# A change to a kernel

A Trainium2 kernel in raw Bass for eight cores. Each change is traced through the code before it is run; then its result is given, and at the end why.

## The inputs

From the reference program:

~~~python
kernel_name = 'mk_macaron_d1_jaxref_1024_b04e4e'
def setup_inputs(seed: int = 0):
    np.random.seed(seed)
    _w = jnp.asarray
    def _L0_attn_setup():
        import jax, jax.numpy as jnp
        import numpy as np
        B, S, D = (2, 2048, 1024)
        H = 16
        K = 21
        HD = D // H
        def _tisa_bias(amplitudes, sharpness, offsets, seq_len):
            rel = jnp.arange(-(seq_len - 1), seq_len, dtype=jnp.float32)
            d = rel[None, None, :] - offsets[:, :, None]
            scores = amplitudes[:, :, None] * jnp.exp(-jnp.abs(sharpness)[:, :, None] * d * d)
            scores = scores.sum(axis=1)
            idx = jnp.arange(seq_len)
            rel_idx = idx[None, :] - idx[:, None] + (seq_len - 1)
            return scores[:, rel_idx]
        key = jax.random.key(seed)
        ks = jax.random.split(key, 7)
        x = jax.random.normal(ks[0], (B, S, D), dtype=jnp.float32)
        w_in = jax.random.normal(ks[1], (D, 3 * D), dtype=jnp.float32) * (1.0 / np.sqrt(D))
        w_gate = jax.random.normal(ks[2], (D, 2 * D), dtype=jnp.float32) * (1.0 / np.sqrt(D))
        b_gate = jnp.zeros((2 * D,), dtype=jnp.float32)
        amplitudes = jax.random.normal(ks[3], (H, K), dtype=jnp.float32) * 0.1
        sharpness = jax.random.uniform(ks[4], (H, K), dtype=jnp.float32, minval=0.05, maxval=0.3)
        max_fv, min_fv = (S // 2, 5)
        offsets = jax.random.uniform(ks[5], (H, K), dtype=jnp.float32, minval=-float(max_fv), maxval=float(max_fv))
        return {'x': x, 'w_in': w_in, 'w_gate': w_gate, 'b_gate': b_gate, 'amplitudes': amplitudes, 'sharpness': sharpness, 'offsets': offsets}
    _L0_attn_in = _L0_attn_setup()
    def _L0_ffn_setup():
        import jax, jax.numpy as jnp
        import numpy as np
        HIDDEN = 1024
        N_ROUTED = 16
        N_SHARED = 2
        TOP_K = 2
        MID_R = HIDDEN // 4
        MID_S = HIDDEN // 2
        key = jax.random.key(seed)
        ks = jax.random.split(key, 8)
        s = 0.02
        return {'x': jax.random.normal(ks[0], (2, 1024, HIDDEN), dtype=jnp.float32), 'router_w': jax.random.normal(ks[1], (HIDDEN, N_ROUTED), dtype=jnp.float32) * s, 'wg_r': jax.random.normal(ks[2], (N_ROUTED, HIDDEN, MID_R), dtype=jnp.float32) * s, 'wu_r': jax.random.normal(ks[3], (N_ROUTED, HIDDEN, MID_R), dtype=jnp.float32) * s, 'wd_r': jax.random.normal(ks[4], (N_ROUTED, MID_R, HIDDEN), dtype=jnp.float32) * s, 'wg_s': jax.random.normal(ks[5], (N_SHARED, HIDDEN, MID_S), dtype=jnp.float32) * s, 'wu_s': jax.random.normal(ks[6], (N_SHARED, HIDDEN, MID_S), dtype=jnp.float32) * s, 'wd_s': jax.random.normal(ks[7], (N_SHARED, MID_S, HIDDEN), dtype=jnp.float32) * s}
    _L0_ffn_in = _L0_ffn_setup()
    _d = {
        "L0_attn_x": _L0_attn_in["x"],
        "L0_attn_w_in": _L0_attn_in["w_in"],
        "L0_attn_w_gate": _L0_attn_in["w_gate"],
        "L0_attn_b_gate": _L0_attn_in["b_gate"],
        "L0_attn_amplitudes": _L0_attn_in["amplitudes"],
        "L0_attn_sharpness": _L0_attn_in["sharpness"],
        "L0_attn_offsets": _L0_attn_in["offsets"],
        "L0_ffn_router_w": _L0_ffn_in["router_w"],
        "L0_ffn_wg_r": _L0_ffn_in["wg_r"],
        "L0_ffn_wu_r": _L0_ffn_in["wu_r"],
        "L0_ffn_wd_r": _L0_ffn_in["wd_r"],
        "L0_ffn_wg_s": _L0_ffn_in["wg_s"],
        "L0_ffn_wu_s": _L0_ffn_in["wu_s"],
        "L0_ffn_wd_s": _L0_ffn_in["wd_s"],
    }
    _x0 = _d["L0_attn_x"]
    _d["L0_attn_x"] = jax.random.normal(jax.random.fold_in(jax.random.key(seed), 1), (8, 2048, 1024), dtype=_x0.dtype)
    del _x0
    return _d
~~~

## The kernel

This version passes the check below. Parts that the changes do not touch are left out, as marked.

~~~python
from contextlib import ExitStack
import numpy as np
import ml_dtypes
import concourse.bass as bass
import concourse.mybir as mybir
from concourse.bass_utils import run_bass_kernel_spmd
F32 = mybir.dt.float32
BF16 = mybir.dt.bfloat16
F16 = mybir.dt.float16
AF = mybir.ActivationFunctionType
ALU = mybir.AluOpType
AXX = mybir.AxisListType.X
S, DM, H, HD = 2048, 1024, 16, 64
NT, NDCH = S // 128, DM // 128
NE, NSH, MIDR, MIDS = 16, 2, 256, 512
TB, NTB = 512, S // 512
NU = NE + 2 * NSH
TAB = 2 * S - 1
NGRP = 8
NBLK = 47
NRING = 3
NXR = 5
EW = 4096
RP = 2048
# ... lines 25 to 34 left out
ENGS = ("tensor", "vector", "scalar", "sync", "gpsimd")
class Ph:
# ... lines 37 to 39 left out
    def wait(self, eng, ev):
        if ev is not None:
            self.items[eng].append(("w", ev))
    def waits(self, eng, evs):
        for ev in evs:
            self.wait(eng, ev)
    def op(self, eng, fn, inc=None, amt=1):
        ev = None
# ... lines 48 to 52 left out
    def dma(self, eng, out, in_, inc, slow=False):
        return self.op(eng, lambda h, o=out, i=in_, s=slow: h.dma_start(
            out=o, in_=i, allow_slow_non_contiguous=s), inc=inc, amt=16)
    def drain(self, eng):
        self.items[eng].append(("o", lambda h: h.drain(), None, 1))
    def emit(self):
        with self.nc.Block() as block:
            for eng in ENGS:
# ... lines 61 to 63 left out
                def run(h, items=items):
                    waited = {}
                    pending = {}
                    def flush():
                        for sname in sorted(pending):
                            v = pending[sname]
                            if waited.get(sname, -1) < v:
# ... lines 71 to 99 left out
def _ap(t, off, dims):
    return bass.AP(t, int(off), [[int(a), int(b)] for a, b in dims])
def build_nc():
# ... lines 103 to 109 left out
    wr_pk = nc.dram_tensor("wr_pk", [NE, 128, WRC], F32, kind="ExternalInput")
    ws_pk = nc.dram_tensor("ws_pk", [NSH, 128, WSC], F32, kind="ExternalInput")
    cf_d = nc.dram_tensor("cf", [128, CFN], F32, kind="ExternalInput")
    cb_d = nc.dram_tensor("cb", [128, 256], BF16, kind="ExternalInput")
    identb_d = nc.dram_tensor("identb", [128, 128], BF16, kind="ExternalInput")
    idf32_d = nc.dram_tensor("idf32", [128, 128], F32, kind="ExternalInput")
    onesf_d = nc.dram_tensor("onesf", [128, 128], F32, kind="ExternalInput")
# ... lines 117 to 125 left out
    h_d = nc.dram_tensor("h_scr", [S, DM], BF16)
# ... lines 127 to 132 left out
    names += [f"dh{i}" for i in range(7)]
    names += [f"{k}{i}" for k in ("drl", "dxx", "do") for i in range(4)]
    names += [f"dp{i}_{j}" for i in range(NRING) for j in range(2)]
# ... lines 136 to 141 left out
    with ExitStack() as octx:
        sems = {n: octx.enter_context(nc.semaphore(n)) for n in cnt}
        def SB(ctx, name, shape, dt):
            return ctx.enter_context(nc.sbuf_tensor(name, shape, dt))
# ... lines 146 to 158 stand in the diff
            return ("v", cnt["v"])
        def sev():
            return ("s", cnt["s"])
        def blanket(ph):
            for e in ENGS:
# ... lines 164 to 166 left out
        def ffn_phase(tag):
            with ExitStack() as ctx:
                ph = Ph(nc, sems, cnt)
                blanket(ph)
                first = tag == 0
# ... lines 172 to 181 stand in the diff
                hst = [htb[:, i * DM: i * DM + DM] for i in range(4)]
                hst += [xrb[:, i * DM: i * DM + DM] for i in range(3)]
                xr = [xrb[:, i * DM: i * DM + DM] for i in range(NXR)]
                xTb = sb("xT", 2 * DM, BF16)
                cmp = xTb
                xT = [xTb[:, i * DM: i * DM + DM] for i in range(2)]
                htf = htb[:, :].bitcast(F32)
                yst = [htf[:, i * DM: i * DM + DM] for i in range(2)]
                gs = sb("gs", 2 * TB, BF16)
# ... lines 191 to 194 left out
                hT = blk[:, 4 * MIDR: 6 * MIDR]
                cf = sb("cf", CFN, F32)
                cb = sb("cb", 256, BF16)
                stats = sb("st", NT * 12, F32)
                mv = sb("mv", NT * 2, F32)
# ... lines 200 to 206 stand in the diff
                wk = sb("wk", 256, F32)
                mb = sb("mb", 256, BF16)
                scA = blkf[:, 0:384]
                scB = blkf[:, 384:768]
# ... lines 211 to 224 left out
                pX = PS(ctx, f"f{tag}_pX", [128, DM], BF16)
                pG = PS(ctx, f"f{tag}_pG", [128, 512], F32)
                pY = PS(ctx, f"f{tag}_pY", [128, DM], F32)
                pS = [PS(ctx, f"f{tag}_pS{i}", [128, DM], F32) for i in range(2)]
                pH = pG[:, 0:128].bitcast(BF16)
                def V(fn, *evs):
                    for e in evs:
                        ph.wait("vector", e)
                    return ph.op("vector", fn, inc="v")
                def A(fn, *evs):
                    for e in evs:
                        ph.wait("scalar", e)
                    return ph.op("scalar", fn, inc="s")
                def T(fn, last=True):
                    return ph.op("tensor", fn, inc="t" if last else None)
                x_in_ev = [None] * 4
                ev_tab_out = None
                st_done = {}
                def group_stats(q4):
                    for t in range(q4 * 4, q4 * 4 + 4):
                        for hh in range(2):
                            ev = V(lambda h, t=t, hh=hh: h.bn_stats(
                                out=stats[:, t * 12 + hh * 6: t * 12 + hh * 6 + 6],
                                in_=xt[:, t * DM + hh * 512: t * DM + hh * 512 + 512]),
                                x_in_ev[q4])
                    return ev
                ev_tab_mm = None
                if first:
# ... lines 253 to 308 left out
                    for ch in range(4):
# ... lines 310 to 312 left out
                        for jg in range(3):
                            q = slot[4 + nq % 2]
                            ev = A(lambda h, q=q, ch=ch, jg=jg, n=n: h.activation(
                                out=q[:, 0:n], in_=slot[ch][:, 0:n], func=AF.Square,
                                bias=cpr[:, 6 + jg: 7 + jg]),
                                ev_rel[ch], ev_cp, ev_q[nq % 2])
                            ev = A(lambda h, q=q, jg=jg, n=n: h.activation(
                                out=q[:, 0:n], in_=q[:, 0:n], func=AF.Exp,
                                scale=cpr[:, 3 + jg: 4 + jg]), ev)
# ... lines 322 to 337 left out
                        for i in range(2):
                            m = min(512, n - 512 * i)
                            ph.wait("tensor", ev_pe[i])
                            ev = T(lambda h, i=i, m=m, ac=ac: h.matmul(
                                pS[i][0:16, 0:m], reduc, ac[:, 512 * i: 512 * i + m],
                                start=True, stop=True))
                            t_exp.append((ch, i, m, ev))
                        ev_ac[ch % 2] = ev_tab_mm = ev
                        if ch % 2:
                            st_done[ch // 2] = group_stats(ch // 2)
                    for args in t_exp:
                        table_exp(*args)
                    ph.waits("sync", ev_pe)
                    ev_tab_out = ph.dma("sync", etab_d[:, :], etab16[0:16, 0:TAB], "det")
                ev_cf = [ph.dma("sync", cf[:, :], cf_d[:, :], "dx"),
                         ph.dma("sync", cb[:, :], cb_d[:, :], "dx")]
                if first:
                    src_s, src_r, qw = ws_pk, wr_pk, "gpsimd"
# ... lines 356 to 361 stand in the diff
                    return (ph.dma(qw, wsg[:, :], src_s[n, :, 0: 2 * NDCH * MIDS],
                                   f"dsg{tag}"),
                            ph.dma(qw, wsd[:, :], src_s[n, :, 2 * NDCH * MIDS: WSC],
                                   f"dsd{tag}"))
                ws_ev = {0: load_shared(0, [x_in_ev[1]])}
                ph.wait(qw, ev_tab_mm)
                ev_pre = []
                for i in range(NRING):
                    for k in range(3):
                        ev = ph.dma(qw, ring[k][:, i * RP: (i + 1) * RP],
# ... lines 372 to 448 stand in the diff
                        gus = [("gu", n, tb, mc) for mc in range(4)]
                        units += gus[:1]
                        if (n, tb) != (0, 0):
                            pn, pt_ = (n, tb - 1) if tb else (n - 1, NTB - 1)
# ... lines 453 to 463 left out
                x_ev = [None] * NT
                def next_address():
                    if addr_q:
                        ph.op("tensor", addr_q.pop(0))
                def unit_parts():
                    i = uat[0]
                    uat[0] += 1
                    kind, n, tb, k = units[i]
                    sl = i % 2
                    ps = pS[sl]
                    pb = (n * NTB + tb) % 2
                    if kind == "gu":
                        def part0():
                            ph.wait("tensor", s_free[sl])
                            ph.wait("tensor", ws_ev[n][0])
                            for c in range(NDCH):
# ... lines 480 to 486 stand in the diff
                            p_ev[("g", i)] = A(lambda h: h.activation(
                                out=gs[:, sl * TB: sl * TB + TB],
                                in_=ps[:, 0:512], func=AF.Silu), ev, gs_free[sl])
                        def part1():
                            for c in range(NDCH):
# ... lines 492 to 498 stand in the diff
                            gu_last[n] = p_ev[("u", i)] = ev
                        def fin():
                            ev = p_ev[("u", i)]
                            ev = V(lambda h: h.tensor_tensor(
                                out=pbuf[:, (pb * 4 + k) * TB: (pb * 4 + k) * TB + TB],
                                in0=ps[:, 512:1024], in1=gs[:, sl * TB: sl * TB + TB],
                                op=ALU.mult), ev, p_ev[("g", i)],
                                dd_ev.get((n * NTB + tb - 2, 3), ev_tab_out))
                            s_free[sl] = gs_free[sl] = ev
                            p_ev[(n, tb, k)] = ev
                            if (n, tb, k) == (0, NTB - 1, 3):
                                ph.wait(qw, gu_last[0])
                                ws_ev[1] = [ph.dma(
                                    qw, wsg[:, :], src_s[1, :, 0: 2 * NDCH * MIDS],
                                    f"dsg{tag}")]
                    else:
                        tile = tb * 4 + k
                        def half(hv):
                            if hv == 0:
                                ph.wait("tensor", s_free[sl])
                                ph.wait("tensor", ws_ev[n][1])
                                ph.wait("tensor", p_ev[(n, tb, 3)])
                            for mc in range(4):
                                ev = T(lambda h, mc=mc: h.matmul(
# ... lines 523 to 533 left out
                        def fin():
                            ev = dd_ev[(n * NTB + tb, k)]
                            s_free[sl] = V(lambda h: h.scalar_tensor_tensor(
                                out=xt[:, tile * DM: tile * DM + DM], in0=ps[:, :],
                                scalar=0.5, in1=xt[:, tile * DM: tile * DM + DM],
                                op0=ALU.mult, op1=ALU.add), ev, x_ev[tile])
                            x_ev[tile] = s_free[sl]
                            if (n, tb, k) == (0, NTB - 1, 3):
                                ph.wait(qw, ev)
                                ws_ev[1].append(ph.dma(
                                    qw, wsd[:, :], src_s[1, :, 2 * NDCH * MIDS: WSC],
                                    f"dsd{tag}"))
                    return part0, part1, fin, ucost[kind]
                def unit():
                    a0, a1, a2, _ = unit_parts()
                    a0()
                    a1()
                    a2()
                ahead = []
                def unit_begin():
                    a0, a1, a2, _ = unit_parts()
                    a0()
                    a1()
                    ahead.append(a2)
                def unit_end():
                    ahead.pop(0)()
                def bc(t, off, dims):
                    return _ap(t, off, [(t.shape[1], 128)] + dims)
# ... lines 562 to 568 stand in the diff
                        out=sm[:, col * 16: col * 16 + 16],
                        in_=bc(src, 0, TE), axis=AXX), ev)
                    ev = V(lambda h: h.tensor_tensor(
                        out=bc(wk, 0, TE), in0=bc(src, 0, TE),
                        in1=bc(sm, col * 16, per_t), op=ALU.is_equal), ev)
                    ev = V(lambda h: h.tensor_tensor(
                        out=bc(wk, 0, TE), in0=bc(wk, 0, TE),
                        in1=bc(cf, CF_REV, per_e), op=ALU.mult), ev, *ev_cf)
# ... lines 577 to 583 left out
                ev_o1 = top(lg, oh1, 0, ev)
                ev = V(lambda h: h.scalar_tensor_tensor(
                    out=lg2[:, :], in0=oh1[:, :], scalar=-1e30, in1=lg[:, :],
                    op0=ALU.mult, op1=ALU.add), ev_o1)
                ev_o2 = top(lg2, oh2, 1, ev)
                ev_mb = V(lambda h: h.tensor_tensor(
                    out=mb[:, :], in0=oh1[:, :], in1=oh2[:, :], op=ALU.add), ev_o2)
# ... lines 591 to 595 left out
                ph.wait("tensor", ev_hf)
# ... lines 597 to 790 left out
                def gather(b):
                    ph.wait("gpsimd", ev_idx)
                    ph.wait("gpsimd", tr_ev.get(b - NXR))
# ... lines 794 to 798 left out
                def transp(b):
                    ph.wait("tensor", xg_ev[b])
                    ph.wait("tensor", xT_ev.get(b - 1, ev_hf))
# ... lines 802 to 809 left out
                def wstep(b):
                    for e in ev_tab:
                        ph.wait(qw, e)
                    ph.wait(qw, d_ev[b - 1])
# ... lines 814 to 839 left out
                def block_g(b):
# ... lines 841 to 843 left out
                    ph.waits("tensor", st_ev.get(b - 2, []))
                    ph.wait("tensor", hc_ev.get(b - 1, ev_pgfree[0]))
# ... lines 846 to 870 left out
                def block_d(b):
                    k = b % 2
                    ph.wait("tensor", hc_ev[b])
                    ph.wait("tensor", yc_ev.get(b - 1, ev_sl))
                    for hv in range(2):
                        for m in range(2):
                            ev = T(lambda h, hv=hv, m=m: h.matmul(
# ... lines 878 to 881 left out
                                last=(m == 1 and hv == 1))
# ... lines 883 to 900 left out
                for b in range(NBLK):
# ... lines 902 to 908 left out
                    while uat[0] < len(units) and budget >= ucost[units[uat[0]][0]] / 2:
                        budget -= ucost[units[uat[0]][0]]
                        a0, a1, a2, _ = unit_parts()
# ... lines 912 to 933 left out
                def cgather(j):
                    t, k = j // 2, j % 2
                    ph.wait("gpsimd", cd_ev.get(j - 8))
# ... lines 937 to 953 left out
                for u in range(rest):
                    unit()
                    goal = max(0, (u - 1) * 24 // rest) if u + 1 < rest else 32
                    while done < goal:
# ... lines 958 to 961 left out
                if not first:
                    for t in range(NT):
                        ph.wait("sync", x_ev[t])
                        if t % 4 == 3:
                            ev = ph.dma(
                                "sync",
                                _ap(out_d, (t - 3) * 128 * DM,
                                    [(DM, 128), (128 * DM, 4), (1, DM)]),
                                _ap(xt, (t - 3) * DM,
                                    [(NT * DM, 128), (DM, 4), (1, DM)]), f"do{t // 4}")
                            out_ev.append(ev)
                    ph.waits("sync", out_ev)
                    ph.op("sync", lambda h: h.nop())
                ph.emit()
        def attn_phase():
            with ExitStack() as ctx:
                ph = Ph(nc, sems, cnt)
                blanket(ph)
# ... lines 980 to 986 stand in the diff
                wpart = [sb(f"w{k}", NDCH * 128, BF16) for k in range(3)]
                pexp = sb("pexp", 2 * 1024, BF16)
                pt = sb("pt", 4 * 1024, BF16)
                num_sb = sb("num", 512, F32)
# ... lines 991 to 999 left out
                on32 = sb("on", 32, BF16)
                stats = sb("st", NT * 12, F32)
                mv = sb("mv", NT * 2, F32)
                vtmp = sb("vt_", NT, F32)
                rstd = sb("rs", NT, F32)
                negmr = sb("nm", NT, F32)
                htb = [pt[:, i * DM: i * DM + DM] for i in range(4)]
                p_s = PS(ctx, "at_ps", [128, 2 * 1024], F32)
                p_n = PS(ctx, "at_pn", [128, 512], F32)
                p_d = PS(ctx, "at_pd", [128, 512], F32)
                p_f = PS(ctx, "at_pf", [128, 2 * 512], F32)
                def V(fn, *evs):
                    ph.waits("vector", evs)
                    return ph.op("vector", fn, inc="v")
                def A(fn, *evs):
                    ph.waits("scalar", evs)
                    return ph.op("scalar", fn, inc="s")
                def G(fn, *evs):
                    ph.waits("gpsimd", evs)
                    return ph.op("gpsimd", fn, inc="g")
                def T(fn, last=True):
                    return ph.op("tensor", fn, inc="t" if last else None)
                def D(eng, out, in_, inc, *evs):
                    ph.waits(eng, evs)
# ... lines 1024 to 1058 left out
                ln_free = [None] * 4
                tr_ev = {}
                hf_ev = {}
                for q4 in range(4):
                    ts = range(q4 * 4, q4 * 4 + 4)
# ... lines 1064 to 1068 left out
                    for t in ts:
                        ev_mv = V(lambda h, t=t: h.bn_aggr(
                            out=mv[:, t * 2: t * 2 + 2],
                            in_=stats[:, t * 12: t * 12 + 12]), ev)
                    c4 = slice(q4 * 4, q4 * 4 + 4)
# ... lines 1074 to 1079 left out
                    ev_rs = A(lambda h, c4=c4: h.activation(
                        out=rstd[:, c4], in_=vtmp[:, c4], func=AF.Sqrt), ev)
                    ev_nm = V(lambda h, q4=q4, c4=c4: h.scalar_tensor_tensor(
# ... lines 1083 to 1086 left out
                    for t in ts:
                        ev_ap = A(lambda h, t=t: h.activation(
                            out=htb[t % 4], in_=xt[:, t * DM: t * DM + DM],
                            func=AF.Identity, bias=negmr[:, t: t + 1],
                            scale=rstd[:, t: t + 1]), ev_nm, ev_rs, tr_ev.get(t - 4))
                        ph.wait("tensor", ev_ap)
                        ph.wait("tensor", ln_free[t % 4])
                        pl = p_s[:, (t % 4) * 512: (t % 4) * 512 + 512].bitcast(BF16)
# ... lines 1095 to 1121 left out
                def project(g, part, tch):
                    st = {}
                    def piece(i):
                        if i == 0:
# ... lines 1126 to 1129 left out
                            for t in range(4):
                                ph.wait("tensor", hf_ev[tch * 4 + t])
                        b = st["b"]
                        if part < 2:
                            for c in (2 * i, 2 * i + 1):
                                ev = T(lambda h, c=c: h.matmul(
# ... lines 1136 to 1139 left out
                                    last=c == NDCH - 1)
                        else:
                            t = tch * 4 + i
                            for c in range(NDCH):
                                ev = T(lambda h, c=c: h.matmul(
# ... lines 1145 to 1148 left out
                                    last=c == NDCH - 1)
# ... lines 1150 to 1153 left out
                    def evac():
# ... lines 1155 to 1176 left out
                        if tch == 3 and part < 2:
# ... lines 1178 to 1180 left out
                            ph.wait("sync", sc_last.get(g - 2))
# ... lines 1182 to 1199 left out
                def norms(g):
# ... lines 1201 to 1256 left out
                    def evac3():
# ... lines 1258 to 1260 left out
                        last = [ev, None]
# ... lines 1262 to 1306 left out
                NS = NGRP * 64
                exp_ev = {}
                mul_ev = {}
                blk_ev = {}
                copy_ev = [None, None]
# ... lines 1312 to 1317 left out
                def scores(s):
                    g, qg, c2, hd = step_of(s)
                    o = kqv(g)
                    base, mb = hd * 64, 64 - hd * 64
                    ph.wait("tensor", exp_ev.get(s - 2))
# ... lines 1323 to 1328 left out
                    if s < 2:
                        for t in range(4):
                            ph.wait("tensor", ln_free[t])
# ... lines 1332 to 1348 left out
                def multiply(s):
                    g, qg, c2, hd = step_of(s)
# ... lines 1351 to 1362 left out
                def pv_num(k):
# ... lines 1364 to 1366 left out
                    if c2 == 0:
                        ph.wait("tensor", copy_ev[0])
                        ph.wait("tensor", v_ev[g])
                    for j in range(2):
                        for hd in range(2):
                            vo = (g % 2) * S + (2 * c2 + j) * 128 + hd * 64
                            po = ((2 * k + hd) % 4) * 1024 + j * 512
                            ev = T(lambda h, hd=hd, vo=vo, po=po, j=j: h.matmul(
# ... lines 1375 to 1377 left out
                                last=(j == 1 and hd == 1))
                    return ev
                def pv_den(k):
                    g, qg, c2, _ = step_of(2 * k)
                    if c2 == 0:
                        ph.wait("tensor", copy_ev[1])
                        if k == 0:
                            ph.wait("tensor", ev_on)
                    for j in range(2):
                        for hd in range(2):
                            po = ((2 * k + hd) % 4) * 1024 + j * 512
                            r = 32 * (2 * j + hd)
                            ev = T(lambda h, po=po, r=r: h.matmul(
                                p_d[r: r + 32, :], on32[:, :], pt[:, po: po + 512],
                                start=(c2 == 0), stop=(c2 == 7)),
                                last=(j == 1 and hd == 1))
                    blk_ev[k] = ev
                    pv_last[g] = ev
                def finish(k, s):
# ... lines 1397 to 1432 left out
                    def scale():
# ... lines 1434 to 1443 left out
                while s < NS + 6 + 15:
# ... lines 1445 to 1458 left out
                    if s >= 4 and k < NS // 2:
                        first = k % 8 == 0
# ... lines 1461 to 1488 left out
                    if s == NS - 64:
                        wg_ev = []
                        for c in range(NDCH):
                            wg_ev.append(D(
                                "gpsimd", hf[:, c * S: c * S + S],
                                w_gate[c * 128: c * 128 + 128, :], "dwg",
                                *[w_used[p] for p in range(3)]))
                        bias = kq[:, 0: 2 * 2 * DM].bitcast(F32)
                        ev_bias = D("sync", bias[:, :],
                                    _ap(b_gate, 0, [(0, 128), (1, 2 * DM)]), "dx",
                                    sc_last[NGRP - 2])
                    s += 1
                while pieces:
# ... lines 1502 to 1505 left out
                g_free = [exp_ev[NS - 2], exp_ev[NS - 1], f_free[0]]
                ph.wait("tensor", f_free[1])
                for e in wg_ev:
                    ph.wait("tensor", e)
                ph.wait("vector", sc_last[NGRP - 1])
                ph.wait("vector", ev_bias)
# ... lines 1512 to 1517 stand in the diff
                        p2 = it % 2
                        ph.wait("tensor", g_free[it % 3])
                        if hv == 0 and t % 4 == 3:
                            for g in range(NGRP):
                                ph.wait("tensor", af_ev[(g, 3 - t // 4)])
                        for part in (1, 0):
                            for c in range(NDCH):
                                ev = T(lambda h, c=c, part=part, t=t, hv=hv,
                                       pb=pb: h.matmul(
                                    pb[:, part * 512: part * 512 + 512],
                                    af[:, c * S + t * 128: c * S + t * 128 + 128],
                                    hf[:, c * S + part * DM + hv * 512:
                                       c * S + part * DM + hv * 512 + 512],
                                    start=(c == 0), stop=(c == NDCH - 1)),
                                    last=c == NDCH - 1)
# ... lines 1533 to 1535 left out
                        a2 = gt[:, p2 * 1024: p2 * 1024 + 512]
                        s2 = sg[:, p2 * 512: p2 * 512 + 512]
                        ev_g = V(lambda h, pb=pb, hv=hv, g2=g2: h.tensor_tensor(
                            out=g2, in0=pb[:, 512:1024],
                            in1=bias[:, DM + hv * 512: DM + hv * 512 + 512],
                            op=ALU.add), ev_g, sg_ev[p2])
                        sg_ev[p2] = A(lambda h, s2=s2, g2=g2: h.activation(
                            out=s2, in_=g2, func=AF.Sigmoid), ev_g, am_ev.get(it - 2),
                            mul_ev[NS - 1])
                        ev_a = V(lambda h, pb=pb, hv=hv, a2=a2: h.tensor_tensor(
                            out=a2, in0=pb[:, 0:512],
                            in1=bias[:, hv * 512: hv * 512 + 512], op=ALU.add), ev,
                            am_ev.get(it - 2))
                        g_free[it % 3] = ev_a
# ... lines 1550 to 1562 stand in the diff
_CACHE = {}
def _consts():
    if "c" not in _CACHE:
        rel = (np.arange(TAB, dtype=np.float32) - (S - 1))
        ind2 = np.zeros((128, 2), dtype=ml_dtypes.bfloat16)
# ... lines 1568 to 1581 left out
        cf[:, CF_K3:CF_K3 + 5] = NRING * np.arange(1, 6)
# ... lines 1583 to 1636 left out
    for core in range(8):
# ... lines 1638 to 1642 left out
~~~

## The check

Each version is built for the chip and then run in the instruction-level simulator with its race detector on. The run must end, and the outputs must be finite and agree with the reference within bounds. A version can fail by a data race, a semaphore race, a deadlock, NaN or inf, wrong values, a read of memory that it has not written, or a refusal by the build. The simulator fills memory that was never written with NaN and refuses most reads of bytes that still belong to an earlier tile.

## Change 1, to the kernel above

~~~diff
--- before.py
+++ after.py
@@ -146,13 +146,14 @@
         def PS(ctx, name, shape, dt):
             return ctx.enter_context(nc.psum_tensor(name, shape, dt))
         xt = SB(octx, "xt", [128, NT * DM], F32)
-        hf = SB(octx, "hf", [128, NDCH * S], BF16)
         identb = SB(octx, "identb_s", [128, 128], BF16)
-        idf32 = SB(octx, "idf32_s", [128, 128], F32)
-        onesf = SB(octx, "onesf_s", [128, 128], F32)
+        idones = SB(octx, "idones_s", [128, 256], F32)
+        idf32 = idones[:, 0:128]
+        onesf = idones[:, 128:256]
         sel = SB(octx, "sel_s", [128, 2], F32)
         ind2 = SB(octx, "ind2_s", [128, 2], BF16)
         rw_im = SB(octx, "rw_im", [128, NDCH * NE], BF16)
+        late = {}
         def tev():
             return ("t", cnt["t"])
         def vev():
@@ -172,10 +173,18 @@
                 AX = [(1, 128)]
                 def sb(name, cols, dt):
                     return SB(ctx, f"f{tag}_{name}", [128, cols], dt)
-                ring = [sb(f"ring{k}", NRING * RP, BF16) for k in range(3)]
+                ro = NRING * RP
+                if first:
+                    hx = hf = sb("hf", NDCH * S, BF16)
+                    ring = [sb("ring0", ro, BF16), sb("ring1", ro, BF16)]
+                    pbuf = sb("p", 2 * 4 * TB, BF16)
+                else:
+                    ring = [sb("ring0", ro, BF16), sb("ring1", ro, BF16)]
+                    pbuf = sb("p", 2 * 4 * TB, BF16)
+                    hx = late["af"]
+                ring.append(sb("ring2", ro, BF16))
                 wsg = sb("wsg", 2 * NDCH * MIDS, BF16)
                 wsd = sb("wsd", 4 * DM, BF16)
-                pbuf = sb("p", 2 * 4 * TB, BF16)
                 xrb = sb("xr", NXR * DM, BF16)
                 htb = sb("ht", 4 * DM, BF16)
                 rhsb = xrb
@@ -200,7 +209,7 @@
                 vtmp = sb("vt", NT, F32)
                 rstd = sb("rs", NT, F32)
                 negmr = sb("nm", NT, F32)
-                lg = sb("lg", 256, F32)
+                lg = sb("lg", 256, F32) if first else idones
                 lg2 = sb("lg2", 256, F32)
                 oh1 = sb("oh1", 256, F32)
                 oh2 = sb("oh2", 256, F32)
@@ -356,6 +365,8 @@
                 else:
                     src_s, src_r, qw = wsb_d, wrb_d, "sync"
                     ph.wait(qw, ("dcv", cnt["dcv"]))
+                    for e in ENGS:
+                        ph.waits(e, late["hd"])
                 def load_shared(n, evs):
                     for e in evs:
                         ph.wait(qw, e)
@@ -372,77 +383,83 @@
                                     src_r[i, :, k * RP: (k + 1) * RP],
                                     f"dp{i}_{tag}")
                     ev_pre.append(ev)
-                pL = [pX, pY[:, 0:512].bitcast(BF16)]
-                ln_free = [None, None]
-                hd_ev = []
-                ht_tr = []
-                hf_ev = []
-                def logits(t):
-                    ph.wait("tensor", hf_ev[t])
-                    for c in range(NDCH):
-                        ev = T(lambda h, t=t, c=c: h.matmul(
-                            pG[:, t * 16: t * 16 + 16],
-                            hf[:, c * S + t * 128: c * S + t * 128 + 128],
-                            rw_im[:, c * 16: c * 16 + 16],
-                            start=(c == 0), stop=(c == NDCH - 1)),
-                            last=(c == NDCH - 1 and t == NT - 1))
-                    return ev
-                def group_scale(q4):
-                    ev = st_done[q4] if q4 in st_done else group_stats(q4)
-                    for t in range(q4 * 4, q4 * 4 + 4):
-                        ev_mv = V(lambda h, t=t: h.bn_aggr(
-                            out=mv[:, t * 2: t * 2 + 2],
-                            in_=stats[:, t * 12: t * 12 + 12]), ev)
-                    c4 = slice(q4 * 4, q4 * 4 + 4)
-                    ev = V(lambda h, q4=q4, c4=c4: h.tensor_scalar(
-                        out=vtmp[:, c4],
-                        in0=_ap(mv, q4 * 8 + 1, [(NT * 2, 128), (2, 4)]),
-                        scalar1=1e-5, scalar2=None, op0=ALU.add), ev_mv)
-                    ev = V(lambda h, c4=c4: h.reciprocal(
-                        out=vtmp[:, c4], in_=vtmp[:, c4]), ev)
-                    ev_rs = A(lambda h, c4=c4: h.activation(
-                        out=rstd[:, c4], in_=vtmp[:, c4], func=AF.Sqrt), ev)
-                    ev_nm = V(lambda h, q4=q4, c4=c4: h.scalar_tensor_tensor(
-                        out=negmr[:, c4],
-                        in0=_ap(mv, q4 * 8, [(NT * 2, 128), (2, 4)]),
-                        scalar=-1.0, in1=rstd[:, c4],
-                        op0=ALU.mult, op1=ALU.mult), ev_rs)
-                    return ev_nm, ev_rs
-                nx = group_scale(0)
-                for q4 in range(4):
-                    ts = range(q4 * 4, q4 * 4 + 4)
-                    ev_nm, ev_rs = nx
-                    if q4 < 3:
-                        nx = group_scale(q4 + 1)
-                    for t in ts:
-                        sl = t % 7
-                        if t >= 7:
-                            ph.wait("scalar", ht_tr[t - 7])
-                            ph.wait("scalar", hd_ev[t - 7])
-                        ev_ap = A(lambda h, t=t, sl=sl: h.activation(
-                            out=hst[sl], in_=xt[:, t * DM: t * DM + DM],
-                            func=AF.Identity, bias=negmr[:, t: t + 1],
-                            scale=rstd[:, t: t + 1]), ev_nm, ev_rs)
-                        ph.wait("sync", ev_ap)
-                        hd_ev.append(ph.dma("sync", h_d[t * 128: t * 128 + 128, :],
-                                            hst[sl], f"dh{sl}"))
-                        ph.wait("tensor", ev_ap)
-                        ph.wait("tensor", ln_free[t % 2])
+                def norm_phase():
+                    pL = [pX, pY[:, 0:512].bitcast(BF16)]
+                    ln_free = [None, None]
+                    hd_ev = []
+                    ht_tr = []
+                    hf_ev = []
+                    def logits(t):
+                        ph.wait("tensor", hf_ev[t])
                         for c in range(NDCH):
-                            ev = T(lambda h, sl=sl, c=c, t=t: h.transpose(
-                                pL[t % 2][:, c * 128: c * 128 + 128],
-                                hst[sl][:, c * 128: c * 128 + 128],
-                                identb[:, :]), last=c == NDCH - 1)
-                        ht_tr.append(ev)
-                        ev_hf = V(lambda h, t=t: h.tensor_copy(
-                            out=_ap(hf, t * 128,
-                                    [(NDCH * S, 128), (S, NDCH), (1, 128)]),
-                            in_=pL[t % 2][:, 0:DM]), ev)
-                        ln_free[t % 2] = ev_hf
-                        hf_ev.append(ev_hf)
-                        if t:
-                            logits(t - 1)
-                ev_lg = logits(NT - 1)
+                            ev = T(lambda h, t=t, c=c: h.matmul(
+                                pG[:, t * 16: t * 16 + 16],
+                                hf[:, c * S + t * 128: c * S + t * 128 + 128],
+                                rw_im[:, c * 16: c * 16 + 16],
+                                start=(c == 0), stop=(c == NDCH - 1)),
+                                last=(c == NDCH - 1 and t == NT - 1))
+                        return ev
+                    def group_scale(q4):
+                        ev = st_done[q4] if q4 in st_done else group_stats(q4)
+                        for t in range(q4 * 4, q4 * 4 + 4):
+                            ev_mv = V(lambda h, t=t: h.bn_aggr(
+                                out=mv[:, t * 2: t * 2 + 2],
+                                in_=stats[:, t * 12: t * 12 + 12]), ev)
+                        c4 = slice(q4 * 4, q4 * 4 + 4)
+                        ev = V(lambda h, q4=q4, c4=c4: h.tensor_scalar(
+                            out=vtmp[:, c4],
+                            in0=_ap(mv, q4 * 8 + 1, [(NT * 2, 128), (2, 4)]),
+                            scalar1=1e-5, scalar2=None, op0=ALU.add), ev_mv)
+                        ev = V(lambda h, c4=c4: h.reciprocal(
+                            out=vtmp[:, c4], in_=vtmp[:, c4]), ev)
+                        ev_rs = A(lambda h, c4=c4: h.activation(
+                            out=rstd[:, c4], in_=vtmp[:, c4], func=AF.Sqrt), ev)
+                        ev_nm = V(lambda h, q4=q4, c4=c4: h.scalar_tensor_tensor(
+                            out=negmr[:, c4],
+                            in0=_ap(mv, q4 * 8, [(NT * 2, 128), (2, 4)]),
+                            scalar=-1.0, in1=rstd[:, c4],
+                            op0=ALU.mult, op1=ALU.mult), ev_rs)
+                        return ev_nm, ev_rs
+                    nx = group_scale(0)
+                    for q4 in range(4):
+                        ts = range(q4 * 4, q4 * 4 + 4)
+                        ev_nm, ev_rs = nx
+                        if q4 < 3:
+                            nx = group_scale(q4 + 1)
+                        for t in ts:
+                            sl = t % 7
+                            if t >= 7:
+                                ph.wait("scalar", ht_tr[t - 7])
+                                ph.wait("scalar", hd_ev[t - 7])
+                            ev_ap = A(lambda h, t=t, sl=sl: h.activation(
+                                out=hst[sl], in_=xt[:, t * DM: t * DM + DM],
+                                func=AF.Identity, bias=negmr[:, t: t + 1],
+                                scale=rstd[:, t: t + 1]), ev_nm, ev_rs)
+                            ph.wait("sync", ev_ap)
+                            hd_ev.append(ph.dma("sync", h_d[t * 128: t * 128 + 128, :],
+                                                hst[sl], f"dh{sl}"))
+                            ph.wait("tensor", ev_ap)
+                            ph.wait("tensor", ln_free[t % 2])
+                            for c in range(NDCH):
+                                ev = T(lambda h, sl=sl, c=c, t=t: h.transpose(
+                                    pL[t % 2][:, c * 128: c * 128 + 128],
+                                    hst[sl][:, c * 128: c * 128 + 128],
+                                    identb[:, :]), last=c == NDCH - 1)
+                            ht_tr.append(ev)
+                            ev_hf = V(lambda h, t=t: h.tensor_copy(
+                                out=_ap(hf, t * 128,
+                                        [(NDCH * S, 128), (S, NDCH), (1, 128)]),
+                                in_=pL[t % 2][:, 0:DM]), ev)
+                            ln_free[t % 2] = ev_hf
+                            hf_ev.append(ev_hf)
+                            if t:
+                                logits(t - 1)
+                    ev_lg = logits(NT - 1)
+                    return hd_ev, ev_hf, ev_lg
+                if first:
+                    hd_ev, ev_hf, ev_lg = norm_phase()
+                else:
+                    hd_ev, ev_hf, ev_lg = late["hd"], None, None
                 units = []
                 for n in range(NSH):
                     for tb in range(NTB):
@@ -480,7 +497,7 @@
                                 ev = T(lambda h, c=c: h.matmul(
                                     ps[:, 0:512],
                                     wsg[:, c * MIDS + k * 128: c * MIDS + k * 128 + 128],
-                                    hf[:, c * S + tb * TB: c * S + tb * TB + TB],
+                                    hx[:, c * S + tb * TB: c * S + tb * TB + TB],
                                     start=(c == 0), stop=(c == NDCH - 1)),
                                     last=c == NDCH - 1)
                                 next_address()
@@ -492,7 +509,7 @@
                                 o = NDCH * MIDS + c * MIDS + k * 128
                                 ev = T(lambda h, c=c, o=o: h.matmul(
                                     ps[:, 512:1024], wsg[:, o: o + 128],
-                                    hf[:, c * S + tb * TB: c * S + tb * TB + TB],
+                                    hx[:, c * S + tb * TB: c * S + tb * TB + TB],
                                     start=(c == 0), stop=(c == NDCH - 1)),
                                     last=c == NDCH - 1)
                                 next_address()
@@ -562,7 +579,10 @@
                 TE = [(16, 16), (1, 16)]
                 per_t = [(1, 16), (0, 16)]
                 per_e = [(0, 16), (1, 16)]
-                ev = V(lambda h: h.tensor_copy(out=lg[:, :], in_=pG[:, 0:256]), ev_lg)
+                if first:
+                    ev = V(lambda h: h.tensor_copy(out=lg[:, :], in_=pG[:, 0:256]), ev_lg)
+                else:
+                    ev = None
                 ev_lgc = ev
                 def top(src, dst, col, ev):
                     ev = V(lambda h: h.reduce_max(
@@ -980,7 +1000,8 @@
                 KQ = 7 * 1024
                 def sb(name, cols, dt):
                     return SB(ctx, f"at_{name}", [128, cols], dt)
-                af = sb("af", NDCH * S, BF16)
+                hf = sb("hf", NDCH * S, BF16)
+                af = late["af"]
                 kq = sb("kq", 2 * KQ, BF16)
                 vt = sb("vt", 2 * S, BF16)
                 ebuf = sb("e", 2 * EW, F16)
@@ -1512,6 +1533,78 @@
                 sg_ev = [None, None]
                 am_ev = {}
                 it = 0
+                pl = p_n[:, :].bitcast(BF16)
+                n_free = copy_ev[0]
+                hd_ev, nt_ev, nf_ev = {}, {}, {}
+                turn_to = []
+                to_norm = []
+                def logits(t):
+                    ph.wait("tensor", nf_ev[t])
+                    if len(nf_ev) == 1:
+                        ph.wait("tensor", copy_ev[1])
+                    for c in range(NDCH):
+                        ev = T(lambda h, c=c: h.matmul(
+                            p_d[:, t * 16: t * 16 + 16],
+                            af[:, c * S + t * 128: c * S + t * 128 + 128],
+                            rw_im[:, c * 16: c * 16 + 16],
+                            start=(c == 0), stop=(c == NDCH - 1)),
+                            last=c == NDCH - 1)
+                    return ev
+                def normalize(t, ev_nm, ev_rs):
+                    sl = t % 4
+                    ev = A(lambda h: h.activation(
+                        out=htb[sl], in_=xt[:, t * DM: t * DM + DM],
+                        func=AF.Identity, bias=negmr[:, t: t + 1],
+                        scale=rstd[:, t: t + 1]), ev_nm, ev_rs,
+                        nt_ev.get(t + 4), hd_ev.get(t + 4), blk_ev[NS // 2 - 1])
+                    ph.wait("sync", ev)
+                    hd_ev[t] = ph.dma("sync", h_d[t * 128: t * 128 + 128, :],
+                                      htb[sl], f"dh{sl}")
+                    ph.wait("tensor", ev)
+                    ph.wait("tensor", n_free if t == NT - 1 else nf_ev[t + 1])
+                    for c in range(NDCH):
+                        ev = T(lambda h, c=c: h.transpose(
+                            pl[:, c * 128: c * 128 + 128],
+                            htb[sl][:, c * 128: c * 128 + 128],
+                            identb[:, :]), last=c == NDCH - 1)
+                    nt_ev[t] = ev
+                    turn_to.append(t)
+                def keep_turned():
+                    t = turn_to.pop(0)
+                    nf_ev[t] = V(lambda h: h.tensor_copy(
+                        out=_ap(af, t * 128, [(NDCH * S, 128), (S, NDCH), (1, 128)]),
+                        in_=pl[:, :]), nt_ev[t])
+                def group_scale(q4, ev):
+                    for t in range(q4 * 4, q4 * 4 + 4):
+                        ev = V(lambda h, t=t: h.bn_aggr(
+                            out=mv[:, t * 2: t * 2 + 2],
+                            in_=stats[:, t * 12: t * 12 + 12]), ev)
+                    c4 = slice(q4 * 4, q4 * 4 + 4)
+                    ev = V(lambda h: h.tensor_scalar(
+                        out=vtmp[:, c4],
+                        in0=_ap(mv, q4 * 8 + 1, [(mv.shape[1], 128), (2, 4)]),
+                        scalar1=1e-5, scalar2=None, op0=ALU.add), ev)
+                    ev = V(lambda h: h.reciprocal(
+                        out=vtmp[:, c4], in_=vtmp[:, c4]), ev)
+                    ev_rs = A(lambda h: h.activation(
+                        out=rstd[:, c4], in_=vtmp[:, c4], func=AF.Sqrt), ev)
+                    ev_nm = V(lambda h: h.scalar_tensor_tensor(
+                        out=negmr[:, c4],
+                        in0=_ap(mv, q4 * 8, [(mv.shape[1], 128), (2, 4)]),
+                        scalar=-1.0, in1=rstd[:, c4],
+                        op0=ALU.mult, op1=ALU.mult), ev_rs)
+                    for t in reversed(range(q4 * 4, q4 * 4 + 4)):
+                        to_norm.append((t, ev_nm, ev_rs))
+                def norm_step():
+                    if turn_to:
+                        keep_turned()
+                        t = turn_last[0]
+                        if t is not None:
+                            turn_last[1] = logits(t)
+                        turn_last[0] = min(nf_ev)
+                    if to_norm:
+                        normalize(*to_norm.pop(0))
+                turn_last = [None, None]
                 for t in reversed(range(NT)):
                     for hv in range(2):
                         pb = banks[it % 3]
@@ -1550,13 +1643,27 @@
                         am_ev[it] = V(lambda h, a2=a2, s2=s2: h.tensor_tensor(
                             out=a2, in0=a2, in1=s2, op=ALU.mult), ev_a, sg_ev[p2])
                         xo = t * DM + hv * 512
-                        V(lambda h, a2=a2, xo=xo: h.tensor_tensor(
+                        ev_x = V(lambda h, a2=a2, xo=xo: h.tensor_tensor(
                             out=xt[:, xo: xo + 512], in0=xt[:, xo: xo + 512],
                             in1=a2, op=ALU.add), am_ev[it])
                         it += 1
+                        if hv == 0:
+                            norm_step()
+                    for hh in range(2):
+                        ev = V(lambda h, t=t, hh=hh: h.bn_stats(
+                            out=stats[:, t * 12 + hh * 6: t * 12 + hh * 6 + 6],
+                            in_=xt[:, t * DM + hh * 512: t * DM + hh * 512 + 512]), ev_x)
+                    if t % 4 == 0:
+                        group_scale(t // 4, ev)
+                while to_norm or turn_to:
+                    norm_step()
+                ev = logits(turn_last[0])
+                V(lambda h: h.tensor_copy(out=idones[:, :], in_=p_d[:, 0:256]), ev)
+                late["hd"] = [hd_ev[t] for t in range(4)]
                 ph.emit()
         out_ev = []
         ffn_phase(0)
+        late["af"] = SB(octx, "af", [128, NDCH * S], BF16)
         attn_phase()
         ffn_phase(1)
     return nc
~~~

### Trace

1. Hunks in diff order.
   - `hf` leaves the outer context. `idf32` and `onesf` become halves of `idones` [128,256] F32, and `late` is added.
   - FFN: `hf` is local when `first`, otherwise `hx = late["af"]`. `pbuf` moves between `ring1` and `ring2`.
   - `lg` is `idones` in the second FFN.
   - The second FFN makes every engine wait on `late["hd"]`, in the branch after the `ev_cf` loads.
   - The norm block becomes `norm_phase`, run only when `first`.
   - The gate and up matmuls read `hx`. The `pG` logits copy runs only when `first`.
   - Attention: local `hf`, shared `af`. New norm, transposes (`p_n`), logits (`p_d`), `h_d` stores on `dh0..3`, and a copy of logits into `idones`.
   - `af` is allocated after the first FFN.

2. Space. `hf` and `af` are each 8*2048*2 = 32768 B. Attention held both before and holds both now. Each FFN held one and holds one. The total does not grow.

3. Schedule of `norm_step`. `group_scale(3)` runs after tile 12, so tile 11 normalizes 15. Tile 10 keeps 15 and normalizes 14. Tile 9 keeps 14, issues logits(15) and normalizes 13. Tile 7 keeps 12, issues logits(13) and normalizes 11. After tile 0 the `while` keeps 4, issues logits(5) and normalizes 3. It ends with keep 0 and logits(1), and logits(0) follows outside. `nf_ev[t + 1]` exists at each `normalize(t)`, because `keep_turned` comes first in the same step. Every wait names an event already emitted, so these lines form no cycle.

4. Does overwriting `af` lose attention output? `keep_turned` writes columns t*128 of each chunk after `nt_ev[t]`. Those transposes follow both gate halves of tile t on TensorE, whose matmuls complete in order. Gate matmuls of later trips read lower tiles. This closes.

5. `p_d` guard: `if len(nf_ev) == 1` waits on `copy_ev[1]`. The first logits call is logits(15), made when `nf_ev` holds 15 and 14, so the length is 2 and the wait is never emitted. Is the old denominator copy still ordered? Only VectorE or ScalarE can read PSUM besides. logits(15) waits on `nf_ev[15]`, a VectorE op, which waits on transposes, which wait on a ScalarE normalize. Both queues are strict FIFO by the Trainium skill's TensorE page, and those ops were queued after `finish`. The counts reached therefore include the copy. Dead guard, harmless.

6. PSUM groups. Each 16-column logits group runs eight matmuls to its end before the next `start`, so clearing the bank's bits hurts no open group. The 1024 bf16 transpose outputs fill one 2 KiB bank, `p_n`, and each reuse waits on the previous evacuation. `n_free = copy_ev[0]` guards the first use.

7. `pt` as staging. ScalarE waits on `blk_ev[NS // 2 - 1]` = `blk_ev[255]`, the last read of `pt`. Later slot reuse waits on `nt_ev.get(t + 4)` and `hd_ev.get(t + 4)`. So the stores of tiles 15 to 4 are each awaited by a later normalize. The stores of tiles 3, 2, 1 and 0 are awaited by nothing in attention; they are saved as `late["hd"]`.

8. Where does the next phase wait for those four stores? In the `else` beside `src_s, src_r, qw = wsb_d, wrb_d, "sync"`: `ph.waits(e, late["hd"])`. Before it in program order, on the same engine, stand `ph.dma("sync", cf[:, :], ...)` and the same for `cb`. Do those destinations touch `pt`?

9. Offsets, from the end of the persistent `af`.
   - Attention: `hf` to 32768; `kq` 2*7168*2 to 61440; `vt` 8192 to 69632; `ebuf` 16384 to 86016; three `wpart` 6144 to 92160; `pexp` 4096 to 96256; `pt` 8192 to 104448. So `htb[0]` is 96256 to 98304.
   - Second FFN: two rings of 12288 to 24576; `pbuf` 8192 to 32768; `ring2` to 45056; `wsg` 16384 to 61440; `wsd` 8192 to 69632; `xrb` 10240 to 79872; `htb` 8192 to 88064; `xT` 4096 to 92160; `gs` 2048 to 94208.
   - Four left-out lines then hold `blk`. Its slices reach 6*256 bf16 and 768 F32, both 3072 B, which puts `cf` at 97280.
   That lies inside `htb[0]`, and it would stay inside `pt` with up to 7 KiB more hidden there. `cf` and `cb` therefore write bytes that the stores of tile 0 (and perhaps 1) read.

10. What could order store before load? `blanket(ph)` precedes; its lines are left out, but the helpers beside it return the `t`, `v` and `s` counts. The last `t` and `v` events follow normalize(0) through transposes, logits and the copy into `idones`; none depends on the store's `dh0`. Both DMAs are issued from sync, but the Trainium skill's DMA page says that nothing orders DMAs across the 16 engines and names the completion semaphore as the ordering available. The same page does say that on one engine an earlier descriptor has finished reading when a later one completes, so stale bytes may be rare on the chip. That is a pipelining property, not a wait, and on the printed lines no wait separates the two accesses.

11. `lg = idones`. The copy destroys `idf32` and `onesf` before the second FFN. No printed line there reads either; the routing code that could is left out, so this stays a secondary doubt. `top` takes `t.shape[1]` = 256, as for the old `lg`. `ev = None` is accepted by `wait`.

12. `ev_hf = None` and `hd_ev` of four entries: printed uses are waits, which accept `None`. `h_d` is stored in attention, and gathers in the second FFN come after the all-engine waits. This closes.

13. Weighing. The transposes, logits and banks hold. The exposed access is the second FFN's `cf` load into bytes of the old `pt`, issued ahead of the only wait for the last four stores; it stands on every schedule unless a left-out blanket or block end covers DMA completion. The lost constants rank second, as wrong values. The forecast is a data race reported at the start of the second FFN, with moderate confidence.

Verdict before the run: it fails with a data race (chance of passing: 38 in 100).

### Result

The version passed the check.

## Why change 1 passed

A near version failed with a data race:

~~~text
RaceCondition: Single-core race (core 0)
WRITE(f1_wk) without proper synchronization with prior op READ(at_pt) that updates dh3 to 96, but this WRITE only waited on dh3 >= 80. The prior op is SDMA packets on HWDGE queue of SP (qSPDynamicHW) engines 0,1,2,3,4,5,6,7,8,9,10,11,12,13,14,15 (#286 on engine 0).
Prior Instruction I-21088 :  SP DMACopy out=[dt.bfloat16@h_scr_set+393216:[[1024, 128], [1, 1024]]] in=[dt.bfloat16@at_pt_set+3072:[[4096, 128], [1, 1024]]] queue=qSPDynamicHW mode=Copy oob_is_err=True cce_op=AluOpType.bypass single_packet=False ant_dge_precooked=True  update:S[dh3]+=16
[cut]
~~~

From that version to this one:

~~~diff
--- before.py
+++ after.py
@@ -181,6 +181,6 @@
                 else:
                     ring = [sb("ring0", ro, BF16), sb("ring1", ro, BF16)]
-                    pbuf = sb("p", NDCH * S - 2 * ro, BF16)
-                    hx = sb("hT", NDCH * S, BF16)
+                    pbuf = sb("p", 2 * 4 * TB, BF16)
+                    hx = late["af"]
                 ring.append(sb("ring2", ro, BF16))
                 wsg = sb("wsg", 2 * NDCH * MIDS, BF16)
@@ -366,5 +366,6 @@
                     src_s, src_r, qw = wsb_d, wrb_d, "sync"
                     ph.wait(qw, ("dcv", cnt["dcv"]))
-                    ph.waits(qw, late["hd"])
+                    for e in ENGS:
+                        ph.waits(e, late["hd"])
                 def load_shared(n, evs):
                     for e in evs:
@@ -1001,5 +1002,5 @@
                     return SB(ctx, f"at_{name}", [128, cols], dt)
                 hf = sb("hf", NDCH * S, BF16)
-                af = sb("af", NDCH * S, BF16)
+                af = late["af"]
                 kq = sb("kq", 2 * KQ, BF16)
                 vt = sb("vt", 2 * S, BF16)
@@ -1663,4 +1664,5 @@
         out_ev = []
         ffn_phase(0)
+        late["af"] = SB(octx, "af", [128, NDCH * S], BF16)
         attn_phase()
         ffn_phase(1)
~~~

The risky place is the reuse of `at_pt`. The last four `h_d` stores, tiles 3 to 0, still read it when attention ends. `late["hd"]` keeps their four events, and `for e in ENGS:` / `ph.waits(e, late["hd"])` makes every engine wait for them.

At this line the near version made only `qw`, which is sync, wait. Its message fits exactly: offset 393216 is 3*128*1024, tile 3, and `at_pt` offset 3072 is `htb[3]`. Before attention `dh3` stands at 32, from tiles 3 and 10. Tiles 15, 11, 7 and 3 raise it to 48, 64, 80 and 96. The 80 is tile 7's store, awaited by ScalarE in `normalize(3)`. In the second FFN `ev = None` replaces the logits copy, and no printed VectorE wait before the first write of `wk` covers 96.

The `cf` and `cb` loads precede the wait on sync, yet share the stores' SP queue. The Trainium skill's DMA page says that when a later descriptor completes, an earlier one on that engine and queue has finished reading. Here a later write follows an earlier read, with 128 partitions on both sides. That this is why the checker accepts them is likely; no message names that pair. The deciding rule, that a compute write such as VectorE's to `wk` must be ordered after the completion of the DMA that reads those bytes, comes from the message.

On a chip. No chip run of this version is shown, and a pass in the simulator leaves that open.

The trace in hindsight. Step 10 went wrong, and 13 built on it. It quoted the page's rule that an earlier descriptor has finished reading, then set it aside as "a pipelining property, not a wait". For a load overwriting bytes that an earlier store on the same queue reads, that is likely the relevant ordering. The warning about dependent DMAs concerns reading what an earlier DMA writes. The `cf`, `cb` and store access patterns all lead with 128 partitions; the page gives its engine formula for a transfer to 128 partitions, and if stores are split alike, each partition goes to the same engine.

Step 9's overlap holds up: from the near message and the printed sizes between `cf` and `wk`, `cb` starts about 448 to 3520 bytes into `pt`, barring padding.

Step 8 quoted the all-engine wait but never asked which VectorE writes, such as `wk`, it protects. With `ev = None`, that was the access to test.

Step 11's doubt about lost constants did not show as wrong values in this run.

To carry over. When a phase reuses bytes that outstanding stores still read, check the stores' completion waits on each engine that writes there, not only the DMA issuer. Treat a later load on the stores' own queue, with the same partition split, as a write after a read before calling it a race.
